# A change to a kernel

A Trainium2 kernel in raw Bass. Each change is traced through the code before it is run; then its result is given, and at the end why.

## The inputs

From the reference program:

~~~python
kernel_name = 'mk_flamingo_gated_d1_seqx_r8_e5e71d'
~~~

The reference program's inputs, by name, type and shape:

~~~text
x: float32 [32, 128, 128]
ctx_2048: float32 [32, 128, 256]
mask_BxS2_fk1: float32 [32, 128]
g_xattn: float32 [1]
g_ffn: float32 [1]
L0_xattn_W_src: float32 [256, 256]
L0_xattn_b_src: float32 [256]
L0_xattn_W_tgt: float32 [128, 128]
L0_xattn_b_tgt: float32 [128]
L0_xattn_W_out: float32 [128, 256]
L0_xattn_b_out: float32 [128]
L0_ffn_router_w: float32 [8, 128]
L0_ffn_w1: float32 [8, 128, 512]
L0_ffn_w2: float32 [8, 512, 128]
~~~

## The kernel

This version passes the check below. Parts that the changes do not touch are left out, as marked.

~~~python
from contextlib import ExitStack
import concourse.bass as bass
from concourse import mybir
F32 = mybir.dt.float32
BF16 = mybir.dt.bfloat16
U32 = mybir.dt.uint32
I32 = mybir.dt.int32
F32R = mybir.dt.float32r
ALU = mybir.AluOpType
ACT = mybir.ActivationFunctionType
AX = mybir.AxisListType
BATCH = 32
T = 128
D = 128
SRC = 256
FCH = SRC // 128
HEADS = 8
HD = D // HEADS
HALF = HEADS // 2
VPAD = 32
EXPERTS = 8
HID = 512
HCH = HID // 128
GROUP = 4
GROUPS = BATCH // GROUP
EPS = 1e-5
SCALE = float(HD) ** -0.5
MASKED = 1e30
LAG_PROJ = 4
LAG_SCORE = 6
LAG_PV = 7
LAG_O = 8
LAG_OUT = 3
LAG_ROUTE = 4
LAG_SEND = 5
STEADY = LAG_SEND
DRAINED = GROUPS + LAG_SEND
ROW = D + 2
CAP = BATCH * T
REGION = CAP + 128
PICKS = 2 * BATCH * T
RING = 8
XRING = 4
LAG_UP = 2
LAG_HT = 3
LAG_DOWN = 4
SLOTS = PICKS // 128 + EXPERTS - 1
SPARE = SLOTS - PICKS // 128
NOWHERE = 1 << 20
SENDS = (range(0, 3), range(3, 6), range(6, 8), range(0))
LATE_MAX = (2,)
def each_step(eng, body):
    for g in range(STEADY):
        for k in range(GROUP):
            body(g, k)
    with eng.Fori(STEADY, GROUPS) as g:
        for k in range(GROUP):
            body(g, k)
    for g in range(GROUPS, DRAINED):
        for k in range(GROUP):
            body(g, k)
def sequence(g, k, lag):
    n = GROUP * g + (k - lag)
    if isinstance(n, int) and not 0 <= n < BATCH:
        return None
    return n
def group(g, lag):
    n = g - lag
    if isinstance(n, int) and not 0 <= n < GROUPS:
        return None
    return n
def outbox(G):
    shared = GROUPS - LAG_ROUTE
    if not isinstance(G, int) or G <= shared:
        return 0, G
    i = (G - shared) % 2
    return i, (G - shared - i) // 2 + (shared if i == 0 else 0)
def each_slot(eng, body):
    for r in range(RING):
        body(0, r)
    with eng.Fori(1, SLOTS // RING) as q:
        for r in range(RING):
            body(q, r)
    for n in range(SLOTS // RING * RING, SLOTS + LAG_DOWN):
        body(n // RING, n % RING)
def slot_of(q, r, lag):
    j = RING * q + (r - lag)
    if isinstance(j, int) and not 0 <= j < SLOTS:
        return None
    return j
def wait(eng, sem, value):
    if not isinstance(value, int) or value > 0:
        eng.wait_ge(sem, value)
def gated_cross_attention_moe(nc, x, ctxT, mask, weights, vectors, w1, w2, ident_c, tables_c,
                              integers_c, rows, picked, out):
    with ExitStack() as stack:
        def sb(name, shape, dt=F32):
            return stack.enter_context(nc.sbuf_tensor(name, shape, dt))
        def bank(name, cols=512):
            return stack.enter_context(nc.psum_tensor(name, [128, cols], F32))
        def sem(name):
            return stack.enter_context(nc.semaphore(name))
        ident = sb("ident", [128, 128])
# ... lines 104 to 130 left out
        w1s = sb("w1s", [128, EXPERTS, HID])
# ... lines 132 to 147 left out
        probT = sb("probT", [128, 2, HEADS, T])
# ... lines 149 to 181 left out
        before = sb("before", [128, EXPERTS], BF16)
# ... lines 183 to 187 left out
        xr = sb("xr", [128, 2, 2, GROUP, ROW])
        total = sb("total", [128, EXPERTS])
        more = sb("more", [128, EXPERTS, BATCH])
        nslots = sb("nslots", [128, EXPERTS])
        upto = sb("upto", [128, EXPERTS, EXPERTS])
        ends = sb("ends", [128, EXPERTS])
        past = sb("past", [128, SLOTS, EXPERTS])
        gone = sb("gone", [128, SLOTS, EXPERTS])
        sexp = sb("sexp", [128, SLOTS])
        sgone = sb("sgone", [128, SLOTS])
        srow = sb("srow", [128, SLOTS])
        slot_row = sb("slot_row", [128, SLOTS], I32)
        slot_exp = sb("slot_exp", [128, SLOTS], I32)
        prow = sb("prow", [128, EXPERTS])
        pad_row = sb("pad_row", [128, EXPERTS], I32)
        w1h = sb("w1h", [128, EXPERTS, HID], F32R)
        w1l = sb("w1l", [128, EXPERTS, HID], F32R)
        xg = sb("xg", [128, RING, ROW])
        xh = sb("xh", [128, XRING, 128], F32R)
        xl = sb("xl", [128, XRING, 128], F32R)
        yo = sb("yo", [128, RING, D])
        hid = probT[:, :, 0:HCH, :]
        hidT = probT[:, :, HCH:2 * HCH, :]
        yb = [half.rearrange("p (g b k d) -> p g b k d", b=GROUP, k=2, d=D)[:, g]
              for half in (w1s[:, :, :].rearrange("p e h -> p (e h)"), maskbc[:, :])
              for g in range(GROUPS // 2)]
        ps_score = [bank("ps_score0"), bank("ps_score1")]
        ps_pT = [bank("ps_pT0"), bank("ps_pT1")]
        ps_xT = bank("ps_xT")
        ps_proj = bank("ps_proj")
        ps_o = bank("ps_o")
        ps_tail = bank("ps_tail")
        ps_y = [ps_proj, ps_o]
        ps_x = [ps_xT, ps_tail]
        s_ident = sem("s_ident")
        s_wts = sem("s_wts")
        s_tables = sem("s_tables")
        s_ints = sem("s_ints")
        s_mask0 = sem("s_mask0")
        s_mask = sem("s_mask")
        s_w1 = sem("s_w1")
        s_ffnw = sem("s_ffnw")
        s_x = sem("s_x")
# ... lines 231 to 273 left out
        s_ln2 = sem("s_ln2")
        s_rs2 = sem("s_rs2")
        s_x2n = sem("s_x2n")
        s_x2Tp = sem("s_x2Tp")
        s_x2nT = sem("s_x2nT")
        s_xr = sem("s_xr")
        s_lg = sem("s_lg")
        s_rt = sem("s_rt")
        s_lexp = sem("s_lexp")
        s_rank = sem("s_rank")
        s_pos = sem("s_pos")
        s_send = [sem(f"s_send{i}") for i in range(2)]
        s_pads = sem("s_pads")
        s_total = sem("s_total")
        s_plan = sem("s_plan")
        s_w1h = sem("s_w1h")
        s_w1l = sem("s_w1l")
        f_load = [sem(f"f_load{i}") for i in range(RING)]
        f_xT = sem("f_xT")
        f_xh = sem("f_xh")
        f_xl = sem("f_xl")
        f_up = sem("f_up")
        f_gelu = sem("f_gelu")
        f_hT = sem("f_hT")
        f_hTs = sem("f_hTs")
        f_down = sem("f_down")
        f_y = sem("f_y")
        f_send = [sem(f"f_send{i}") for i in range(RING)]
        f_settled = sem("f_settled")
        s_yb = [sem(f"s_yb{i}") for i in range(GROUPS)]
        s_y1 = sem("s_y1")
        s_y2 = sem("s_y2")
        s_out = sem("s_out")
        ROUTE = 23
        SELECTED = 18
        STATS = 2 * GROUP
        POS = 5
        SEND = 16 * 2 * GROUP
        PLAN = 16
        PAD_ROWS = 3
        x_v = x.rearrange("b t d -> t b d")
        out_v = out.rearrange("b t d -> t b d")
        picked_v = picked.rearrange("(b t k) d -> t b k d", t=T, k=2)
        mask_v = mask.rearrange("b t -> (b t)").unsqueeze(0)
        M0 = 2 * GROUP * T
        ROWS = (slice(0, 64), slice(64, 128))
        OTHER = (64, 0)
        def flat(ap):
            return ap.rearrange("p a b -> p (a b)")
        def heads(ap):
            return ap.rearrange("p (h s) -> p h s", h=HALF)
        def seqs(ap):
            return ap.rearrange("p (b s) -> p b s", b=GROUP)
        block = stack.enter_context(nc.Block())
        @block.sync
        def _(sp):
            def row_of(at, highest):
                return nc.values_load(
                    at, engines=[mybir.EngineType.SP], min_val=0, max_val=highest,
                    skip_runtime_bounds_check_because="no expert has more than CAP rows, and no "
                    "slot past an expert's last one starts behind SPARE slots of zeros")
            sp.dma_start(xs[:, 0:GROUP, :], x_v[:, 0:GROUP, :]).then_inc(s_x, 16)
            sp.dma_start(ident[:, :], ident_c).then_inc(s_ident, 16)
            sp.dma_start(wts[:, :], weights).then_inc(s_wts, 16)
            sp.dma_start(vecs[:, :], vectors.broadcast_to([128, D + 2])).then_inc(s_wts, 16)
            for b in range(2):
                sp.dma_start(ctxs[:, b, :, :], ctxT[:, b, :, :]).then_inc(s_ctx[b], 16)
            sp.dma_start(maskbc[:, 0:M0], mask_v[:, 0:M0].broadcast_to([128, M0])).then_inc(s_mask0, 16)
            sp.dma_start(tables[:, :], tables_c).then_inc(s_tables, 16)
# ... lines 343 to 348 left out
            def penalise(n, r):
                sp.wait_ge(s_kb, n + 1)
                for h in range(2):
                    sp.dma_start(kblk[OTHER[h]:OTHER[h] + 1, r, HALF * h:HALF * (h + 1), :],
                                 maskrow[:, bass.ds(T * n, T)].unsqueeze(1).broadcast_to([1, HALF, T])
                                 ).then_inc(s_penal[r], 16)
            def loads(g, more=True, experts=False):
                if more:
                    sp.wait_ge(s_x, 16 * (g + 1))
                    sp.dma_start(xs[:, bass.ds(GROUP * (g + 1), GROUP), :],
                                 x_v[:, bass.ds(GROUP * (g + 1), GROUP), :]).then_inc(s_x, 16)
                    wait(sp, s_mask, 16 * (g - 1))
                    sp.dma_start(maskbc[:, bass.ds(GROUP * T * (g + 1), GROUP * T)],
                                 mask_v[:, bass.ds(GROUP * T * (g + 1), GROUP * T)]
                                 .broadcast_to([128, GROUP * T])).then_inc(s_mask, 16)
                for b in range(GROUP):
                    sp.wait_ge(s_proj, GROUP * g + (b - GROUP + 1))
                    sp.dma_start(ctxs[:, b, :, :],
                                 ctxT[:, bass.ds(GROUP * g + b, 1), :, :]
                                 .rearrange("p o c t -> p (o c) t")).then_inc(s_ctx[b], 16)
                    penalise(GROUP * (g - 1) + b, b % 2)
                    if experts:
                        e = EXPERTS // GROUP * b
                        sp.dma_start(w1s[:, e:e + EXPERTS // GROUP, :],
                                     w1[e:e + EXPERTS // GROUP, :, :].rearrange("e d h -> d e h")
                                     ).then_inc(s_w1, 16)
            sp.wait_ge(s_pen, 1)
            loads(1)
# ... lines 377 to 390 left out
            for e in range(EXPERTS):
                r = row_of(pad_row[0:1, e:e + 1], EXPERTS * REGION - 128)
                sp.dma_start(rows[bass.ds(r, 128), :], padrow[:, :]).then_inc(s_pads, 16)
            sp.wait_ge(s_plan, PLAN)
            first = [row_of(slot_row[0:1, r:r + 1], (EXPERTS + 1) * REGION - 128) for r in range(RING)]
# ... lines 396 to 398 left out
            for r in range(RING):
                sp.dma_start(xg[:, r, :], rows[bass.ds(first[r], 128), :]).then_inc(f_load[r], 16)
            def load(j, r):
                at = row_of(slot_row[0:1, j:j + 1] if isinstance(j, int)
                            else slot_row[0:1, bass.ds(j, 1)], (EXPERTS + 1) * REGION - 128)
                sp.wait_ge(f_send[r], 2 * (j - r))
                sp.dma_start(xg[:, r, :], rows[bass.ds(at, 128), :]).then_inc(f_load[r], 16)
            with sp.Fori(1, SLOTS // RING) as q:
                for r in range(RING):
# ... lines 408 to 410 left out
            for r in range(RING):
                sp.wait_ge(f_send[r], 16 * len(range(r, SLOTS, RING)))
            for G in range(GROUPS):
                sp.dma_start(yb[G], picked_v[:, GROUP * G:GROUP * (G + 1), :, :]).then_inc(s_yb[G], 16)
            sp.wait_ge(s_out, 16 * GROUPS)
        @block.gpsimd
        def _(pool):
# ... lines 418 to 422 left out
            def step(g, k):
                G = group(g, 0)
# ... lines 425 to 432 left out
                G = group(g, LAG_OUT)
# ... lines 434 to 447 left out
                G = group(g, LAG_SEND)
# ... lines 449 to 460 left out
                G = group(g, 0)
# ... lines 462 to 472 left out
            def settled():
                carriers.append(None)
                c = len(carriers) % 32
                return nc.gpsimd.tensor_tensor(pscratch[0:1, c:c + 1], minus_half[0:1, 0:1],
                                               minus_half[0:1, 0:1], ALU.add)
            each_step(pool, step)
            def send(j, r):
                pool.wait_ge(f_y, j + 1)
                wait(pool, f_settled, j)
                settled().then_inc(f_settled, 1)
                nc.gpsimd.indirect_dma_start(
                    out=picked, out_offset=bass.IndirectOffsetOnAxis(
                        ap=xg[:, r, D + 1:D + 2].bitcast(I32), axis=0),
                    in_=yo[:, r, :], in_offset=None, bounds_check=bound,
                    oob_is_err=False).then_inc(f_send[r], 16)
            for r in range(RING):
                send(r, r)
# ... lines 490 to 495 left out
        def _(act):
            act.wait_ge(s_wts, 32)
            nc.scalar.activation(tgates[:, :], gates, ACT.Tanh).then_inc(s_gate, 1)
            def normalise(G, seqs_of):
                for b in seqs_of:
                    nc.scalar.activation(
                        xn[:, b, :], xs[:, bass.ds(GROUP * G + b, 1), :].rearrange("p o d -> p (o d)"),
                        ACT.Identity, bias=mr1[:, b:b + 1], scale=rs1[:, b:b + 1]).then_inc(s_xn, 1)
            def step(g, k):
                n = sequence(g, k, LAG_PROJ)
                if n is not None:
                    act.wait_ge(s_xT, n + 1)
                    wait(act, s_proj, n - 1)
                    nc.scalar.activation(xnT[:, (k - LAG_PROJ) % 2, :], ps_xT[:, 0:T],
                                         ACT.Copy).then_inc(s_xnT, 1)
                n = sequence(g, k, LAG_PV)
                if n is not None:
                    r = (k - LAG_PV) % 2
                    wait(act, s_pv, n - 1)
                    for h in range(2):
                        act.wait_ge(s_pT, 2 * n + (h + 1))
                        nc.scalar.activation(flat(probT[:, r, HALF * h:HALF * (h + 1), :]),
                                             ps_pT[h][:, :], ACT.Copy).then_inc(s_pTs, 1)
                G = group(g, LAG_OUT)
                if k == 0 and G is not None:
                    act.wait_ge(s_onTp, G + 1)
                    wait(act, s_oproj, G)
                    nc.scalar.activation(flat(onT[:, :, :]), ps_tail[:, :], ACT.Copy).then_inc(s_onT, 1)
                n = sequence(g, k, LAG_PROJ)
                if n is not None:
# ... lines 526 to 530 left out
                    nc.scalar.activation(
                        vals[:, (k - LAG_PROJ) % 4, :, 0:HD],
                        ps_proj[:, 2 * T:3 * T].rearrange("p (h c) -> p h c", c=HD),
                        ACT.Copy).then_inc(s_v, 1)
                n = sequence(g, k, LAG_SCORE)
                if n is not None:
                    r = (k - LAG_SCORE) % 2
                    for h in range(2):
                        act.wait_ge(s_cen, 2 * n + (h + 1))
                        p = prob[:, r, HALF * h:HALF * (h + 1), :]
                        if h == 1 and k in LATE_MAX:
                            wait(act, s_pT, 2 * (n - 1))
                            for j in range(HALF):
                                last = nc.scalar.activation(
                                    p[:, j, :], ps_score[1][:, j * T:(j + 1) * T], ACT.Exp,
                                    scale=SCALE, bias=nmax[:, r, j:j + 1])
                        else:
                            last = nc.scalar.activation(flat(p), flat(p), ACT.Exp, scale=SCALE)
                        last.then_inc(s_exp, 1)
                G = group(g, LAG_ROUTE)
                if k == 0 and G is not None:
                    act.wait_ge(s_x2Tp, G + 1)
                    wait(act, s_lg, G)
                    nc.scalar.activation(flat(x2nT[:, :, :]), ps_tail[:, :],
                                         ACT.Copy).then_inc(s_x2nT, 1)
                n = sequence(g, k, LAG_PV)
                if n is not None:
                    act.wait_ge(s_pv, n + 1)
                    wait(act, s_o, n)
                    nc.scalar.activation(flat(oT[:, :, :]), ps_o[:, 0:2 * T], ACT.Copy).then_inc(s_oT, 1)
                G = group(g, LAG_ROUTE)
                if k == 2 and G is not None:
# ... lines 563 to 565 left out
                G = group(g, LAG_ROUTE)
                if k == 3 and G is not None:
                    box, used = outbox(G)
                    wait(act, s_send[box], SEND * used)
                    for i in range(2):
                        nc.scalar.activation(xr[:, box, i, :, 0:D], x2n[:, :, :],
                                             ACT.Copy).then_inc(s_xr, 1)
                G = group(g, 0)
                if k == 2 and G is not None:
                    act.wait_ge(s_mr1, G + 1)
                    wait(act, s_xT, GROUP * (G - 1) + 3)
                    normalise(G, range(3))
                if k == 3 and G is not None:
                    wait(act, s_xT, GROUP * G)
                    normalise(G, range(3, GROUP))
            each_step(act, step)
            act.wait_ge(s_w1, 16 * GROUP)
            for e in range(EXPERTS):
                nc.scalar.activation(w1h[:, e, :], w1s[:, e, :], ACT.Copy).then_inc(s_w1h, 1)
            nc.scalar.activation(ascratch[:, :], tgates[:, :], ACT.Gelu)
            def work(q, r):
                j = slot_of(q, r, 0)
                if j is not None:
                    act.wait_ge(f_xT, j + 1)
                    wait(act, f_up, j - XRING + 1)
                    nc.scalar.activation(xh[:, r % XRING, :], ps_x[r % 2][:, 0:128],
                                         ACT.Copy).then_inc(f_xh, 1)
                j = slot_of(q, r, LAG_UP)
                if j is not None:
                    i = (r - LAG_UP) % 2
                    act.wait_ge(f_up, j + 1)
                    wait(act, f_hT, j - 1)
                    nc.scalar.activation(hid[:, i, :, :], heads(ps_score[i][:, :]),
                                         ACT.Gelu).then_inc(f_gelu, 1)
            each_slot(act, work)
            for G in range(GROUPS):
                act.wait_ge(s_y2, G + 1)
                act.dma_start(out_v[:, GROUP * G:GROUP * (G + 1), :],
                              xs[:, GROUP * G:GROUP * (G + 1), :]).then_inc(s_out, 16)
        @block.vector
        def _(dve):
            carriers = []
            def settled():
                carriers.append(None)
                c = len(carriers) % 32
                nc.vector.memset(scratch[:, c:c + 1], 0.0)
            def statistics(G, s, st, mv, ve, nm, done, used):
                wait(dve, used, GROUP * G)
                settled()
                for b in range(GROUP):
                    nc.vector.bn_stats(st[:, b, :], xs[:, bass.ds(GROUP * G + b, 1), :]
                                       .rearrange("p o d -> p (o d)")).then_inc(s, 1)
                dve.wait_ge(s, STATS * G + GROUP)
# ... lines 619 to 640 left out
            def late_setup():
                nc.vector.memset(padrow[:, 0:D], 0.0).then_inc(s_pad0, 1)
                nc.vector.memset(before[:, :], 0.0).then_inc(s_late, 1)
                nc.vector.memset(ones_b[:, :], 1.0).then_inc(s_late, 1)
                nc.vector.memset(rsum[:, :, :], 1.0).then_inc(s_late, 1)
                dve.wait_ge(s_tables, 32)
                dve.wait_ge(s_ints, 16)
                nc.vector.tensor_copy(padrow[:, D:ROW].bitcast(I32), padmeta).then_inc(s_pad0, 1)
                nc.vector.tensor_copy(strict_b[:, :], strict).then_inc(s_late, 1)
                nc.vector.tensor_scalar(regions[:, :], iota8, float(REGION), None, ALU.mult).then_inc(s_late, 1)
                dve.wait_ge(s_late, 5)
                settled()
            def routing(G):
                at = [0]
                def then(ins):
                    at[0] += 1
                    ins.then_inc(s_rt, 1)
                def done(count):
                    dve.wait_ge(s_rt, ROUTE * G + count)
                def per_expert(ap):
                    return ap.unsqueeze(2).broadcast_to([128, GROUP, EXPERTS])
                def first():
                    logits = seqs(ps_tail[:, :])[:, :, 0:EXPERTS]
                    dve.wait_ge(s_lg, G + 1)
# ... lines 665 to 699 left out
                def third():
                    done(17)
                    then(nc.vector.reciprocal(tinv[:, :], tsum[:, :]))
                    done(18)
                    then(nc.vector.tensor_reduce(picks[:, :], sel_b[:, :, :].rearrange("p b e -> p e b"),
                                                 AX.X, ALU.add))
                    done(19)
                    then(nc.vector.tensor_scalar(tw[:, :], tinv[:, :], tgates[:, 1:2], None, ALU.mult))
                    done(21)
                    assert at[0] == 21
                return first, second, third
            def label(G):
                box, used = outbox(G)
                wait(dve, s_send[box], SEND * used)
                nc.vector.tensor_copy(
                    xr[:, box, :, :, D + 1].bitcast(I32),
                    dest[:, bass.ds(GROUP * G, GROUP), :].rearrange("p b k -> p k b")).then_inc(s_rt, 1)
                dve.wait_ge(s_rt, ROUTE * G + 21)
                nc.vector.tensor_tensor(
                    xr[:, box, :, :, D].rearrange("p k b -> p b k"), topp[:, :, :],
                    tw[:, :].unsqueeze(2).broadcast_to([128, GROUP, 2]), ALU.mult).then_inc(s_rt, 1)
                dve.wait_ge(s_rt, ROUTE * G + ROUTE)
            def place_picks(G):
                dve.wait_ge(s_rank, G + 1)
                nc.vector.tensor_tensor(
                    place[:, :, :], ps_tail[:, 0:GROUP * EXPERTS].rearrange("p (b e) -> p b e", b=GROUP),
                    regions[:, :].unsqueeze(1).broadcast_to([128, GROUP, EXPERTS]),
                    ALU.add).then_inc(s_pos, 1)
            def position(G):
# ... lines 729 to 739 left out
                nc.vector.tensor_copy(posi[:, box, :, :], pos[:, :, :]).then_inc(s_pos, 1)
            def plan():
                at = [0]
                def then(ins):
                    at[0] += 1
                    ins.then_inc(s_plan, 1)
                    dve.wait_ge(s_plan, at[0])
                dve.wait_ge(s_total, 1)
                then(nc.vector.tensor_copy(total[:, :], ps_tail[:, 0:EXPERTS]))
                then(nc.vector.tensor_tensor(prow[:, :], total[:, :], regions[:, :], ALU.add))
                then(nc.vector.tensor_copy(pad_row[:, :], prow[:, :]))
                then(nc.vector.tensor_scalar(srow[:, 0:BATCH], iota[:, 0:BATCH], 128.0, None, ALU.mult))
                then(nc.vector.tensor_tensor(
                    more[:, :, :], total[:, :].unsqueeze(2).broadcast_to([128, EXPERTS, BATCH]),
                    srow[:, 0:BATCH].unsqueeze(1).broadcast_to([128, EXPERTS, BATCH]), ALU.is_gt))
                then(nc.vector.tensor_reduce(nslots[:, :], more[:, :, :], AX.X, ALU.add))
                then(nc.vector.tensor_tensor(
                    upto[:, :, :], below,
                    nslots[:, :].unsqueeze(1).broadcast_to([128, EXPERTS, EXPERTS]), ALU.mult))
                then(nc.vector.tensor_reduce(ends[:, :], upto[:, :, :], AX.X, ALU.add))
                then(nc.vector.tensor_tensor(
                    past[:, :, :], iota[:, 0:SLOTS].unsqueeze(2).broadcast_to([128, SLOTS, EXPERTS]),
                    ends[:, :].unsqueeze(1).broadcast_to([128, SLOTS, EXPERTS]), ALU.is_ge))
                then(nc.vector.tensor_tensor(
                    gone[:, :, :], past[:, :, :],
                    nslots[:, :].unsqueeze(1).broadcast_to([128, SLOTS, EXPERTS]), ALU.mult))
                then(nc.vector.tensor_reduce(sexp[:, :], past[:, :, :], AX.X, ALU.add))
                then(nc.vector.tensor_reduce(sgone[:, :], gone[:, :, :], AX.X, ALU.add))
                then(nc.vector.tensor_tensor(srow[:, :], iota[:, 0:SLOTS], sgone[:, :], ALU.subtract))
                then(nc.vector.tensor_scalar(sgone[:, :], srow[:, :], 128.0, None, ALU.mult))
                then(nc.vector.scalar_tensor_tensor(slot_row[:, :], sexp[:, :], float(REGION),
                                                    sgone[:, :], ALU.mult, ALU.add))
                then(nc.vector.tensor_scalar(slot_exp[:, :], sexp[:, :], float(EXPERTS - 1), None,
                                             ALU.min))
                assert at[0] == PLAN
            parts = []
            def step(g, k):
# ... lines 777 to 801 left out
                if n is not None:
                    r = (k - LAG_SCORE) % 2
                    wait(dve, s_pT, 2 * (n - 1))
                    for h in range(2):
# ... lines 806 to 810 left out
                        else:
                            nc.vector.tensor_tensor(
                                prob[:, r, HALF * h:HALF * (h + 1), :], heads(ps_score[h][:, :]),
                                rowmax[:, r, HALF * h:HALF * (h + 1)].unsqueeze(2)
                                .broadcast_to([128, HALF, T]), ALU.subtract).then_inc(s_cen, 1)
                if k == 3 and group(g, LAG_ROUTE) is not None:
                    parts[2]()
# ... lines 818 to 834 left out
                G = group(g, LAG_ROUTE)
# ... lines 836 to 839 left out
                G = group(g, LAG_OUT)
                if k == 3 and G is not None:
# ... lines 842 to 845 left out
                    for b in range(GROUP):
                        nc.vector.tensor_scalar(
                            x2n[:, b, :],
                            xs[:, bass.ds(GROUP * G + b, 1), :].rearrange("p o d -> p (o d)"),
                            nm2[:, b:b + 1], rs2[:, b:b + 1], ALU.add, ALU.mult).then_inc(s_x2n, 1)
                G = group(g, 0)
# ... lines 852 to 854 left out
                G = group(g, LAG_OUT)
                if k == 1 and G is not None:
                    dve.wait_ge(s_oproj, G + 1)
                    wait(dve, s_xo, GROUP * G + GROUP)
                    x4 = xs[:, bass.ds(GROUP * G, GROUP), :]
                    nc.vector.tensor_tensor(x4, seqs(ps_tail[:, :]), x4, ALU.add).then_inc(s_x2, 1)
                    dve.wait_ge(s_x2, G + 1)
                    statistics(G, s_st2, st2, mv2, ve2, nm2, (s_nm2, s_ln2), s_x2n)
                G = group(g, LAG_ROUTE)
                if k == 2 and G is not None:
                    parts[:] = routing(G)
                    parts[0]()
                if isinstance(g, int) and (g, k) == (0, 1):
                    early_setup()
                if isinstance(g, int) and (g, k) == (1, 0):
                    late_setup()
            each_step(dve, step)
            plan()
            for e in range(EXPERTS):
                dve.wait_ge(s_w1h, e + 1)
                nc.vector.tensor_tensor(w1l[:, e, :], w1s[:, e, :], w1h[:, e, :].bitcast(F32),
                                        ALU.subtract).then_inc(s_w1l, 1)
            def work(q, r):
                j = slot_of(q, r, 0)
                if j is not None:
                    dve.wait_ge(f_xh, j + 1)
                    wait(dve, f_up, j - XRING + 1)
                    nc.vector.tensor_tensor(xl[:, r % XRING, :], ps_x[r % 2][:, 0:128],
                                            xh[:, r % XRING, :].bitcast(F32),
                                            ALU.subtract).then_inc(f_xl, 1)
                j = slot_of(q, r, LAG_HT)
                if j is not None:
                    i = (r - LAG_HT) % 2
                    dve.wait_ge(f_hT, j + 1)
                    wait(dve, f_down, j - 1)
                    nc.vector.tensor_copy(hidT[:, i, :, :], heads(ps_pT[i][:, :])).then_inc(f_hTs, 1)
                j = slot_of(q, r, LAG_DOWN)
                if j is not None:
                    i = (r - LAG_DOWN) % RING
                    dve.wait_ge(f_down, j + 1)
                    wait(dve, f_send[i], 2 * (j - i))
                    nc.vector.tensor_scalar(yo[:, i, :], ps_y[i % 2][:, 0:D], xg[:, i, D:D + 1], None,
                                            ALU.mult).then_inc(f_y, 1)
            each_slot(dve, work)
            for G in range(GROUPS):
                x4 = xs[:, GROUP * G:GROUP * (G + 1), :]
                dve.wait_ge(s_yb[G], 16)
                nc.vector.tensor_tensor(x4, x4, yb[G][:, :, 0, :], ALU.add).then_inc(s_y1, 1)
                dve.wait_ge(s_y1, G + 1)
                nc.vector.tensor_tensor(x4, x4, yb[G][:, :, 1, :], ALU.add).then_inc(s_y2, 1)
        @block.tensor
        def _(pe):
            pe.wait_ge(s_setup, 1)
            nc.tensor.matmul(ps_tail[:, 0:D], bval.broadcast_to([128, 128]), wout_g[:, 1, :],
                             start=True, stop=True).then_inc(s_bias, 1)
            pe.wait_ge(s_ident, 16)
            def step(g, k):
                n = sequence(g, k, LAG_PROJ)
                if n is not None:
                    pe.wait_ge(s_xn, n + 1)
                    wait(pe, s_xnT, n)
                    nc.tensor.transpose(ps_xT[:, 0:T], xn[:, (k - LAG_PROJ) % GROUP, :],
                                        ident[:, :]).then_inc(s_xT, 1)
                n = sequence(g, k, LAG_SCORE)
                if n is not None:
                    r = (k - LAG_SCORE) % 2
                    if isinstance(n, int) and n == 0:
                        pe.wait_ge(s_ones, 2)
                    pe.wait_ge(s_q, 2 * n + 2)
                    pe.wait_ge(s_penal[r], 16 * (n - r) + 32)
                    for h in range(2):
                        wait(pe, s_exp if h == 1 and (k - 1) % GROUP in LATE_MAX else s_cen,
                             2 * n + (h - 1))
                        nc.tensor.matmul(ps_score[h][:, :], qT[:, r, h, :],
                                         flat(kblk[:, r, HALF * h:HALF * (h + 1), :]),
                                         start=True, stop=True).then_inc(s_sc, 1)
                G = group(g, LAG_OUT)
                if k == 0 and G is not None:
                    pe.wait_ge(s_on, GROUP * G + GROUP)
                    wait(pe, s_pos, POS * (G - 2) + 1)
                    for b in range(GROUP):
                        last = nc.tensor.transpose(ps_tail[:, b * T:(b + 1) * T], on[:, b, :], ident[:, :])
                    last.then_inc(s_onTp, 1)
                n = sequence(g, k, LAG_O)
                if n is not None:
                    pe.wait_ge(s_oT, n + 1)
                    for h in range(2):
                        last = nc.tensor.transpose(ps_o[:, h * T:(h + 1) * T], oT[:, h, :], ident[:, :])
                    last.then_inc(s_o, 1)
                n = sequence(g, k, LAG_PV)
                if n is not None:
                    r = (k - LAG_PV) % 2
                    for h in range(2):
                        pe.wait_ge(s_exp, 2 * n + (h + 1))
                        wait(pe, s_pTs, 2 * n + (h - 1))
                        for j in range(HALF):
                            last = nc.tensor.transpose(ps_pT[h][:, j * T:(j + 1) * T],
                                                       prob[:, r, HALF * h + j, :], ident[:, :])
                        last.then_inc(s_pT, 1)
                n = sequence(g, k, LAG_PROJ)
                if n is not None:
# ... lines 956 to 967 left out
                    nc.tensor.matmul(ps_proj[:, 3 * T:4 * T], xnT[:, r, :], wout_g[:, 0, :],
                                     start=True, stop=True).then_inc(s_proj, 1)
                G = group(g, LAG_ROUTE)
                if k == 0 and G is not None:
                    pe.wait_ge(s_x2n, GROUP * G + GROUP)
                    pe.wait_ge(s_onT, min(G + 2, GROUPS) if isinstance(G, int) else G + 2)
                    wait(pe, s_pos, POS * (G - 1) + 1)
                    for b in range(GROUP):
                        last = nc.tensor.transpose(ps_tail[:, b * T:(b + 1) * T], x2n[:, b, :], ident[:, :])
                    last.then_inc(s_x2Tp, 1)
                G = group(g, LAG_OUT)
                if k == 1 and G is not None:
                    pe.wait_ge(s_onT, G + 1)
                    wait(pe, s_x2nT, G)
                    for b in range(GROUP):
                        last = nc.tensor.matmul(ps_tail[:, b * D:(b + 1) * D], onT[:, b, :],
                                                wout_g[:, 1, :], start=True, stop=True)
                    last.then_inc(s_oproj, 1)
                G = group(g, LAG_ROUTE)
                if k == 2 and G is not None:
                    pe.wait_ge(s_x2nT, G + 1)
                    wait(pe, s_x2, min(G + 2, GROUPS) if isinstance(G, int) else G + 2)
                    wait(pe, s_pos, POS * (G - 1) + 1)
                    for b in range(GROUP):
                        last = nc.tensor.matmul(ps_tail[:, b * 128:(b + 1) * 128], x2nT[:, b, :],
                                                router, start=True, stop=True)
                    last.then_inc(s_lg, 1)
                n = sequence(g, k, LAG_PV)
                if n is not None:
                    r = (k - LAG_PV) % 2
                    if isinstance(n, int) and n == 0:
                        pe.wait_ge(s_pool0, 1)
                    pe.wait_ge(s_pTs, 2 * n + 2)
                    pe.wait_ge(s_v, n + 1)
                    wait(pe, s_on, n)
                    for h in range(HEADS):
                        q = h % HALF
                        last = nc.tensor.matmul(
                            ps_o[VPAD * q:VPAD * (q + 1), (h // HALF) * T:(h // HALF + 1) * T],
                            vals[:, (k - LAG_PV) % 4, h, :], probT[:, r, h, :], start=True, stop=True)
                    last.then_inc(s_pv, 1)
                G = group(g, LAG_ROUTE)
                if k == 3 and G is not None:
                    pe.wait_ge(s_rt, ROUTE * G + SELECTED)
                    if isinstance(G, int) and G == 0:
                        pe.wait_ge(s_late, 5)
                    nc.tensor.matmul(ps_tail[:, 0:GROUP * EXPERTS], strict_b[:, :], flat(sel_b[:, :, :]),
                                     start=True, stop=False)
                    for b in range(GROUP - 1):
                        left = GROUP - 1 - b
                        nc.tensor.matmul(
                            ps_tail[:, EXPERTS * (b + 1):EXPERTS * GROUP], ones_b[:, :],
                            sel_b[:, b, :].unsqueeze(1).broadcast_to([128, left, EXPERTS]),
                            start=False, stop=False)
                    nc.tensor.matmul(ps_tail[:, 0:GROUP * EXPERTS], ones_b[:, :],
                                     before[:, :].unsqueeze(1).broadcast_to([128, GROUP, EXPERTS]),
                                     start=False, stop=True).then_inc(s_rank, 1)
            each_step(pe, step)
            pe.wait_ge(s_pos, POS * GROUPS)
            nc.tensor.matmul(ps_tail[:, 0:EXPERTS], ones_b[:, :], before[:, :], start=True,
                             stop=True).then_inc(s_total, 1)
            pe.wait_ge(s_ffnw, 16 * EXPERTS)
            pe.wait_ge(s_w1l, EXPERTS)
            pe.wait_ge(s_plan, PLAN)
            def experts_of(first, count):
                at = (slot_exp[0:1, first:first + count] if isinstance(first, int)
                      else slot_exp[0:1, bass.ds(first, count)])
                _, values = nc.values_load_multi_w_load_instructions(
                    at, engines=[mybir.EngineType.PE], min_val=0, max_val=EXPERTS - 1,
                    skip_runtime_bounds_check_because="the plan takes the minimum with the last expert")
                return [bass.ds(v, 1) for v in values]
            turn = {}
            def work(q, r):
                if r == 0:
                    first = RING * q - LAG_DOWN if not isinstance(q, int) or q > 0 else 0
                    count = RING - LAG_UP + LAG_DOWN
                    if isinstance(q, int):
                        count = min(RING * q + RING - LAG_UP, SLOTS) - first
                    turn["experts"] = experts_of(first, count)
                    turn["first"] = 0 if isinstance(q, int) and q == 0 else -LAG_DOWN
                def expert(lag):
                    return turn["experts"][r - lag - turn["first"]]
                j = slot_of(q, r, 0)
                if j is not None:
                    pe.wait_ge(f_load[r], 2 * (j - r) + 16)
                    wait(pe, f_xl, j - 1)
                    nc.tensor.transpose(ps_x[r % 2][:, 0:128], xg[:, r, 0:D], ident[:, :]).then_inc(f_xT, 1)
                j = slot_of(q, r, LAG_UP)
                if j is not None:
                    i = (r - LAG_UP) % 2
                    e = expert(LAG_UP)
                    pe.wait_ge(f_xl, j + 1)
                    wait(pe, f_gelu, j - 1)
                    for a, w, first in ((xh, w1h, True), (xl, w1h, False), (xh, w1l, False)):
                        last = nc.tensor.matmul(ps_score[i][:, :], a[:, (r - LAG_UP) % XRING, :],
                                                w[:, e, :].rearrange("p o h -> p (o h)"),
                                                start=first, stop=(w is w1l))
                    last.then_inc(f_up, 1)
                j = slot_of(q, r, LAG_HT)
                if j is not None:
                    i = (r - LAG_HT) % 2
                    pe.wait_ge(f_gelu, j + 1)
                    wait(pe, f_hTs, j - 1)
                    for c in range(HCH):
                        last = nc.tensor.transpose(ps_pT[i][:, c * 128:(c + 1) * 128], hid[:, i, c, :],
                                                   ident[:, :])
                    last.then_inc(f_hT, 1)
                j = slot_of(q, r, LAG_DOWN)
                if j is not None:
                    i = (r - LAG_DOWN) % 2
                    e = expert(LAG_DOWN)
                    pe.wait_ge(f_hTs, j + 1)
                    wait(pe, f_y, j - 1)
                    for c in range(HCH):
                        last = nc.tensor.matmul(ps_y[i][:, 0:D], hidT[:, i, c, :],
                                                w2s[:, e, c, :].rearrange("p o d -> p (o d)"),
                                                start=(c == 0), stop=(c == HCH - 1))
                    last.then_inc(f_down, 1)
            each_slot(pe, work)
def kernel(x, ctx_2048, mask_BxS2_fk1, g_xattn, g_ffn, L0_xattn_W_src, L0_xattn_b_src,
           L0_xattn_W_tgt, L0_xattn_b_tgt, L0_xattn_W_out, L0_xattn_b_out, L0_ffn_router_w,
           L0_ffn_w1, L0_ffn_w2):
    import numpy as np
    import concourse.bacc as bacc
    from concourse.bass_utils import run_bass_kernel_spmd
    router = np.zeros((128, 128), np.float32)
    router[:, :EXPERTS] = np.asarray(L0_ffn_router_w).T
    ctx = np.asarray(ctx_2048)
    b_src, b_tgt, b_out = (np.asarray(a) for a in (L0_xattn_b_src, L0_xattn_b_tgt, L0_xattn_b_out))
    def chunks(a):
        return np.concatenate([a[:128], a[128:]], axis=1)
    dest = np.arange(PICKS, dtype=np.int32).reshape(BATCH, T, 2).transpose(1, 0, 2).reshape(T, -1)
    arrays = {
# ... lines 1101 to 1109 left out
        "tables_c": np.concatenate([
            np.kron(np.eye(HEADS), np.ones((HD, 1))), np.tile(np.arange(SLOTS + EXPERTS), (128, 1)),
            np.triu(np.ones((128, 128)), 1),
            np.tile(np.tril(np.ones((EXPERTS, EXPERTS))).reshape(1, -1), (128, 1))],
            axis=1).astype(np.float32),
        "integers_c": np.concatenate([dest, np.tile(np.array([0, NOWHERE], np.int32), (128, 1))], axis=1),
    }
    nc = bacc.Bacc("TRN2", target_bir_lowering=False, num_devices=1)
    arrays = {k: np.ascontiguousarray(a) for k, a in arrays.items()}
    args = {k: nc.dram_tensor(k, a.shape, mybir.dt.from_np(a.dtype), kind="ExternalInput").ap()
            for k, a in arrays.items()}
    out = nc.dram_tensor("out", [BATCH, T, D], F32, kind="ExternalOutput").ap()
    rows = nc.dram_tensor("rows", [(EXPERTS + 1) * REGION, ROW], F32, kind="Internal").ap()
    picked = nc.dram_tensor("picked", [PICKS, D], F32, kind="Internal").ap()
# ... lines 1124 to 1127 left out
~~~

## The check

Each version is built for the chip and then run in the instruction-level simulator with its race detector on. The run must end, and the outputs must be finite and agree with the reference within bounds. A version can fail by a data race, a semaphore race, a deadlock, NaN or inf, wrong values, a read of memory that it has not written, or a refusal by the build. The simulator fills memory that was never written with NaN and refuses most reads of bytes that still belong to an earlier tile.

## Change 1, to the kernel above

~~~diff
--- before.py
+++ after.py
@@ -41,9 +41,8 @@
 PICKS = 2 * BATCH * T
 RING = 8
 XRING = 4
-LAG_UP = 2
-LAG_HT = 3
-LAG_DOWN = 4
+LAG_UP = 1
+LAG_DOWN = 2
 SLOTS = PICKS // 128 + EXPERTS - 1
 SPARE = SLOTS - PICKS // 128
 NOWHERE = 1 << 20
@@ -200,14 +199,11 @@
         slot_exp = sb("slot_exp", [128, SLOTS], I32)
         prow = sb("prow", [128, EXPERTS])
         pad_row = sb("pad_row", [128, EXPERTS], I32)
-        w1h = sb("w1h", [128, EXPERTS, HID], F32R)
-        w1l = sb("w1l", [128, EXPERTS, HID], F32R)
         xg = sb("xg", [128, RING, ROW])
-        xh = sb("xh", [128, XRING, 128], F32R)
-        xl = sb("xl", [128, XRING, 128], F32R)
+        xt = sb("xt", [128, XRING, 128])
+        w1c = sb("w1c", [128, 2, HID])
         yo = sb("yo", [128, RING, D])
         hid = probT[:, :, 0:HCH, :]
-        hidT = probT[:, :, HCH:2 * HCH, :]
         yb = [half.rearrange("p (g b k d) -> p g b k d", b=GROUP, k=2, d=D)[:, g]
               for half in (w1s[:, :, :].rearrange("p e h -> p (e h)"), maskbc[:, :])
               for g in range(GROUPS // 2)]
@@ -286,16 +282,12 @@
         s_pads = sem("s_pads")
         s_total = sem("s_total")
         s_plan = sem("s_plan")
-        s_w1h = sem("s_w1h")
-        s_w1l = sem("s_w1l")
         f_load = [sem(f"f_load{i}") for i in range(RING)]
         f_xT = sem("f_xT")
-        f_xh = sem("f_xh")
-        f_xl = sem("f_xl")
+        f_xt = sem("f_xt")
+        f_w1 = sem("f_w1")
         f_up = sem("f_up")
         f_gelu = sem("f_gelu")
-        f_hT = sem("f_hT")
-        f_hTs = sem("f_hTs")
         f_down = sem("f_down")
         f_y = sem("f_y")
         f_send = [sem(f"f_send{i}") for i in range(RING)]
@@ -324,6 +316,13 @@
             return ap.rearrange("p (h s) -> p h s", h=HALF)
         def seqs(ap):
             return ap.rearrange("p (b s) -> p b s", b=GROUP)
+        def experts_of(engine, first, count):
+            at = (slot_exp[0:1, first:first + count] if isinstance(first, int)
+                  else slot_exp[0:1, bass.ds(first, count)])
+            _, values = nc.values_load_multi_w_load_instructions(
+                at, engines=[engine], min_val=0, max_val=EXPERTS - 1,
+                skip_runtime_bounds_check_because="the plan takes the minimum with the last expert")
+            return [bass.ds(v, 1) for v in values]
         block = stack.enter_context(nc.Block())
         @block.sync
         def _(sp):
@@ -579,22 +578,19 @@
                     wait(act, s_xT, GROUP * G)
                     normalise(G, range(3, GROUP))
             each_step(act, step)
-            act.wait_ge(s_w1, 16 * GROUP)
-            for e in range(EXPERTS):
-                nc.scalar.activation(w1h[:, e, :], w1s[:, e, :], ACT.Copy).then_inc(s_w1h, 1)
             nc.scalar.activation(ascratch[:, :], tgates[:, :], ACT.Gelu)
             def work(q, r):
                 j = slot_of(q, r, 0)
                 if j is not None:
                     act.wait_ge(f_xT, j + 1)
                     wait(act, f_up, j - XRING + 1)
-                    nc.scalar.activation(xh[:, r % XRING, :], ps_x[r % 2][:, 0:128],
-                                         ACT.Copy).then_inc(f_xh, 1)
+                    nc.scalar.activation(xt[:, r % XRING, :], ps_x[r % 2][:, 0:128],
+                                         ACT.Copy).then_inc(f_xt, 1)
                 j = slot_of(q, r, LAG_UP)
                 if j is not None:
                     i = (r - LAG_UP) % 2
                     act.wait_ge(f_up, j + 1)
-                    wait(act, f_hT, j - 1)
+                    wait(act, f_down, j - 1)
                     nc.scalar.activation(hid[:, i, :, :], heads(ps_score[i][:, :]),
                                          ACT.Gelu).then_inc(f_gelu, 1)
             each_slot(act, work)
@@ -870,24 +866,19 @@
                     late_setup()
             each_step(dve, step)
             plan()
-            for e in range(EXPERTS):
-                dve.wait_ge(s_w1h, e + 1)
-                nc.vector.tensor_tensor(w1l[:, e, :], w1s[:, e, :], w1h[:, e, :].bitcast(F32),
-                                        ALU.subtract).then_inc(s_w1l, 1)
+            dve.wait_ge(s_w1, 16 * GROUP)
+            turn = {}
             def work(q, r):
                 j = slot_of(q, r, 0)
+                if r == 0 and j is not None:
+                    first = RING * q
+                    count = min(RING, SLOTS - first) if isinstance(q, int) else RING
+                    turn["experts"] = experts_of(mybir.EngineType.DVE, first, count)
                 if j is not None:
-                    dve.wait_ge(f_xh, j + 1)
-                    wait(dve, f_up, j - XRING + 1)
-                    nc.vector.tensor_tensor(xl[:, r % XRING, :], ps_x[r % 2][:, 0:128],
-                                            xh[:, r % XRING, :].bitcast(F32),
-                                            ALU.subtract).then_inc(f_xl, 1)
-                j = slot_of(q, r, LAG_HT)
-                if j is not None:
-                    i = (r - LAG_HT) % 2
-                    dve.wait_ge(f_hT, j + 1)
-                    wait(dve, f_down, j - 1)
-                    nc.vector.tensor_copy(hidT[:, i, :, :], heads(ps_pT[i][:, :])).then_inc(f_hTs, 1)
+                    wait(dve, f_up, j - 1)
+                    nc.vector.tensor_copy(
+                        w1c[:, r % 2, :],
+                        w1s[:, turn["experts"][r], :].rearrange("p o h -> p (o h)")).then_inc(f_w1, 1)
                 j = slot_of(q, r, LAG_DOWN)
                 if j is not None:
                     i = (r - LAG_DOWN) % RING
@@ -1027,15 +1018,7 @@
             nc.tensor.matmul(ps_tail[:, 0:EXPERTS], ones_b[:, :], before[:, :], start=True,
                              stop=True).then_inc(s_total, 1)
             pe.wait_ge(s_ffnw, 16 * EXPERTS)
-            pe.wait_ge(s_w1l, EXPERTS)
             pe.wait_ge(s_plan, PLAN)
-            def experts_of(first, count):
-                at = (slot_exp[0:1, first:first + count] if isinstance(first, int)
-                      else slot_exp[0:1, bass.ds(first, count)])
-                _, values = nc.values_load_multi_w_load_instructions(
-                    at, engines=[mybir.EngineType.PE], min_val=0, max_val=EXPERTS - 1,
-                    skip_runtime_bounds_check_because="the plan takes the minimum with the last expert")
-                return [bass.ds(v, 1) for v in values]
             turn = {}
             def work(q, r):
                 if r == 0:
@@ -1043,43 +1026,35 @@
                     count = RING - LAG_UP + LAG_DOWN
                     if isinstance(q, int):
                         count = min(RING * q + RING - LAG_UP, SLOTS) - first
-                    turn["experts"] = experts_of(first, count)
+                    turn["experts"] = experts_of(mybir.EngineType.PE, first, count)
                     turn["first"] = 0 if isinstance(q, int) and q == 0 else -LAG_DOWN
                 def expert(lag):
                     return turn["experts"][r - lag - turn["first"]]
                 j = slot_of(q, r, 0)
                 if j is not None:
                     pe.wait_ge(f_load[r], 2 * (j - r) + 16)
-                    wait(pe, f_xl, j - 1)
+                    wait(pe, f_xt, j - 1)
                     nc.tensor.transpose(ps_x[r % 2][:, 0:128], xg[:, r, 0:D], ident[:, :]).then_inc(f_xT, 1)
                 j = slot_of(q, r, LAG_UP)
                 if j is not None:
                     i = (r - LAG_UP) % 2
-                    e = expert(LAG_UP)
-                    pe.wait_ge(f_xl, j + 1)
+                    pe.wait_ge(f_xt, j + 1)
+                    pe.wait_ge(f_w1, j + 1)
                     wait(pe, f_gelu, j - 1)
-                    for a, w, first in ((xh, w1h, True), (xl, w1h, False), (xh, w1l, False)):
-                        last = nc.tensor.matmul(ps_score[i][:, :], a[:, (r - LAG_UP) % XRING, :],
-                                                w[:, e, :].rearrange("p o h -> p (o h)"),
-                                                start=first, stop=(w is w1l))
+                    for c in range(HCH):
+                        last = nc.tensor.matmul(
+                            ps_score[i][:, c * 128:(c + 1) * 128],
+                            w1c[:, i, c * 128:(c + 1) * 128],
+                            xt[:, (r - LAG_UP) % XRING, :], start=True, stop=True)
                     last.then_inc(f_up, 1)
-                j = slot_of(q, r, LAG_HT)
-                if j is not None:
-                    i = (r - LAG_HT) % 2
-                    pe.wait_ge(f_gelu, j + 1)
-                    wait(pe, f_hTs, j - 1)
-                    for c in range(HCH):
-                        last = nc.tensor.transpose(ps_pT[i][:, c * 128:(c + 1) * 128], hid[:, i, c, :],
-                                                   ident[:, :])
-                    last.then_inc(f_hT, 1)
                 j = slot_of(q, r, LAG_DOWN)
                 if j is not None:
                     i = (r - LAG_DOWN) % 2
                     e = expert(LAG_DOWN)
-                    pe.wait_ge(f_hTs, j + 1)
+                    pe.wait_ge(f_gelu, j + 1)
                     wait(pe, f_y, j - 1)
                     for c in range(HCH):
-                        last = nc.tensor.matmul(ps_y[i][:, 0:D], hidT[:, i, c, :],
+                        last = nc.tensor.matmul(ps_y[i][:, 0:D], hid[:, i, c, :],
                                                 w2s[:, e, c, :].rearrange("p o d -> p (o d)"),
                                                 start=(c == 0), stop=(c == HCH - 1))
                     last.then_inc(f_down, 1)
~~~

### Trace

1. The hunks, in order.
 - Constants: `LAG_UP` 2→1, `LAG_DOWN` 4→2, `LAG_HT` removed.
 - SBUF: `w1h`, `w1l`, `xh`, `xl` and the alias `hidT` go; `xt [128,4,128]` and `w1c [128,2,512]`, both F32, come.
 - Semaphores: `s_w1h`, `s_w1l`, `f_xh`, `f_xl`, `f_hT`, `f_hTs` go; `f_xt`, `f_w1` come.
 - `experts_of` becomes shared and takes an engine.
 - ACT: the `w1h` loop and its `s_w1` wait go; the copy of `ps_x` writes `xt`; the Gelu waits on `f_down`.
 - DVE: the `w1l` loop goes; `s_w1` is awaited; a register-indexed copy `w1s`→`w1c` replaces the `xl` and `hidT` work.
 - PE: the `s_w1l` wait goes; four fp32 matmuls write `ps_score[i]`; the hidden transposes into `ps_pT` go; the down matmuls read `hid`.

2. Is the arithmetic still the same function? `ps_x` holds `xg` transposed, [D, tokens], and `xt` copies it. A matmul gives `lhsT.T @ rhs`, so `w1c[:, i, c*128:(c+1)*128]` against `xt` gives [128 hidden, 128 tokens] in columns c*128 onward. `heads` splits 512 columns into 4×128, so after Gelu `hid[:, i, c, :]` is hidden chunk c by tokens. This is what the old `hidT` held after its transpose. The down matmul uses it as stationary with `w2s[:, e, c, :]`, giving [tokens, D]. Layout and chunk order match, and plain F32 replaces the split F32R product, so precision is not reduced.

3. Four matmuls, each `start=True, stop=True`, go to one bank. Does a later start harm an earlier chunk? The Trainium skill's PSUM page says `first_mm` clears bits and not data across the bank. Each chunk is a one-matmul group over its own 128 columns, and nothing accumulates afterwards, so chunk 0's data survives chunks 1 to 3. Each output is 512 bytes, within one bank, with matching F32 operands from SBUF.

4. Trip counts. `SLOTS` = 64+7 = 71 and `SLOTS // RING` = 8. The bodies are q=0, the loop q=1..7, then n = 64..72. At n=70 the copy and transpose serve slot 70, at n=71 the up serves slot 70, at n=72 the down serves slot 70. All engines take their last slot.

5. PE expert indices.
 - q=0: first 0, count min(7,71)=7, `turn["first"]`=0; at r=7 the down index is 5.
 - Loop: first 8q-2, count 8-1+2=9, index r-2+2=r, at most 7.
 - q=8: first 62, count min(71,71)-62=9; index 0 is slot 62, which is n=64's j.
 - q=9: first 70, count min(79,71)-70=1; index 0 is slot 70.
 No index leaves its list or `slot_exp`.

6. DVE expert indices. q=0 loads slots 0..7; the loop loads 8q..8q+7; q=8 loads count min(8,7)=7, and r=7 has j=71, which `slot_of` makes None. At q=9, r=0 the slot is 72, so `if r == 0 and j is not None` skips the load. `turn["experts"][r]` is always present. The values are capped at 7 by the plan's `ALU.min`.

7. May DVE's load read `slot_exp` before its own write lands? The Trainium skill's VectorE page warns that same-engine read-after-write needs a semaphore. `then` does `dve.wait_ge(s_plan, at[0])` after every plan instruction, the sixteenth being the `slot_exp` write. That wait precedes every load. `w1s` comes from four DMAs of 16, and `dve.wait_ge(s_w1, 16 * GROUP)` asks for 64, the full count; an earlier DMA's partial completion cannot meet it.

8. `w1c` ring. DVE writes `w1c[:, r % 2]` for slot j after `f_up` ≥ j-1, so slots through j-2 have been multiplied. Slot 2 waits for 1, slot 9 for 8, slot 70 for 69. PE reads index (r-1)%2; at r=0 that is 1 and j=8q-1 is odd. It waits `f_w1` ≥ j+1. Both directions are covered.

9. `xt` ring of 4. ACT writes r%4 for slot j after `f_up` ≥ j-3, so slot j-4 is finished. PE reads (r-1)%4 after `f_xt` ≥ j+1; at r=0 the index is 3, agreeing with 8q-1. The bank `ps_x[r % 2]` is rewritten after `f_xt` ≥ j-1, when slot j-2 has been copied; DVE no longer reads that bank, so ACT's count suffices.

10. `hid` and `ps_score`. Gelu of slot j waits `f_up` ≥ j+1 and `f_down` ≥ j-1, so the down of slot j-2, reader of the same half, is complete. PE rewrites `ps_score[i]` after `f_gelu` ≥ j-1, so Gelu j-2 has read it. Down waits `f_gelu` ≥ j+1. `ps_y` is rewritten after `f_y` ≥ j-1. No two engines share a bank unordered here.

11. Did the removed `s_w1l` wait order the end of attention? It used to place PE after all ACT and DVE steps. DVE is now covered by `s_plan`. ACT is covered for up and Gelu because slot 0's up waits `f_xt` ≥ 1, which follows ACT's steps. Only the first transposes come earlier, into `ps_xT` and `ps_tail`. ACT's printed `ps_tail` copies raise `s_onT` and `s_x2nT`, both awaited by PE before oproj and router. ACT's `ps_xT` copy raises `s_xnT`; PE's projection lines are partly left out, but its printed matmul consumes that `xnT`, and the later attention chain (`s_v`, `s_exp`, `s_pTs`) also follows that copy on ACT's FIFO. PE waited for `s_pTs` of sequence 31, which ACT raises after the last `ps_xT` copy. That orders the bank. ACT's lines 563 to 565 are left out.

12. `yb` for groups 0 to 3 lies over `w1s`, and `w1s` is now read until slot 70. Can the gather overwrite it early? SP waits every `f_send[r]` to its full count, including slot 70 on r=6. That send waits `f_y` ≥ 71, which DVE raises after `f_down` ≥ 71, itself after PE's up of slot 70 waited `f_w1` ≥ 71. All 71 `w1s` reads are finished by then, with no reliance on queue order.

13. Deadlock. At step j, PE's up of j-1 needs ACT's copy in step j-1 and DVE's `w1c` copy in step j-1. DVE reaches the latter after its output of slot j-4, which needs PE's down from step j-2, and `f_up` ≥ j-2, also from PE step j-2. PE's down of j-2 needs Gelu j-2 from ACT step j-1, which needs the up from PE step j-1 and the down of j-4. `f_y` ≥ j-3 comes from DVE step j-2. Every dependence points to an earlier PE step or to ACT and DVE work which that step released. With j=0 to 2 the nonpositive waits vanish. The ring of 8 is safe as well: load j needs send j-8, whose down was in PE step j-6.

14. Legality. The copy is SBUF to SBUF, [128,512] to [128,512], all starting at partition 0, with one input, so no two-input quadrant hazard. The DVE output index (r-2)%8 at r=0 is 6, and `2 * (j - i)` = 2*(8q-8) is 16 per earlier use. Space shrinks: 32 KiB of `w1h` and `w1l` go, against 6 KiB for `xt` and `w1c`. `mybir.EngineType.DVE` in the load helper is a new name there; DVE is the engine's internal name, and register-indexed DVE operands already occur in `xs[:, bass.ds(...)]`.

15. Weighing. No fault follows from the printed lines. The riskiest new access is the late read of `w1s` under `yb`, closed by `sp.wait_ge(f_send[r], 16 * len(range(r, SLOTS, RING)))` with the `f_w1` chain. What remains is the build's handling of register loads on DVE and the left-out lines. The forecast is a pass.

Verdict before the run: it passes the check (chance of passing: 90 in 100).

### Result

The version passed the check. It also gave the right result on a Trainium2 chip.

## Why change 1 passed

A near version was refused by the build:

~~~text
AssertionError: a register-held lhsT / LDWEIGHTS address is not supported with float32 operands
  line 875, in gated_cross_attention_moe: @block.tensor
  line 1048, in _: each_slot(pe, work)
  line 79, in each_slot: body(0, r)
  line 1032, in work: last = nc.tensor.matmul(
~~~

From that version to this one (the hunks that bear on the fault; 3 others are left out):

~~~diff
--- before.py
+++ after.py
@@ -202,4 +202,5 @@
         xg = sb("xg", [128, RING, ROW])
         xt = sb("xt", [128, XRING, 128])
+        w1c = sb("w1c", [128, 2, HID])
         yo = sb("yo", [128, RING, D])
         hid = probT[:, :, 0:HCH, :]
@@ -285,4 +286,5 @@
         f_xT = sem("f_xT")
         f_xt = sem("f_xt")
+        f_w1 = sem("f_w1")
         f_up = sem("f_up")
         f_gelu = sem("f_gelu")
@@ -858,5 +867,17 @@
             each_step(dve, step)
             plan()
+            dve.wait_ge(s_w1, 16 * GROUP)
+            turn = {}
             def work(q, r):
+                j = slot_of(q, r, 0)
+                if r == 0 and j is not None:
+                    first = RING * q
+                    count = min(RING, SLOTS - first) if isinstance(q, int) else RING
+                    turn["experts"] = experts_of(mybir.EngineType.DVE, first, count)
+                if j is not None:
+                    wait(dve, f_up, j - 1)
+                    nc.vector.tensor_copy(
+                        w1c[:, r % 2, :],
+                        w1s[:, turn["experts"][r], :].rearrange("p o h -> p (o h)")).then_inc(f_w1, 1)
                 j = slot_of(q, r, LAG_DOWN)
                 if j is not None:
@@ -1026,11 +1039,11 @@
                 if j is not None:
                     i = (r - LAG_UP) % 2
-                    e = expert(LAG_UP)
                     pe.wait_ge(f_xt, j + 1)
+                    pe.wait_ge(f_w1, j + 1)
                     wait(pe, f_gelu, j - 1)
                     for c in range(HCH):
                         last = nc.tensor.matmul(
                             ps_score[i][:, c * 128:(c + 1) * 128],
-                            w1s[:, e, c * 128:(c + 1) * 128].rearrange("p o h -> p (o h)"),
+                            w1c[:, i, c * 128:(c + 1) * 128],
                             xt[:, (r - LAG_UP) % XRING, :], start=True, stop=True)
                     last.then_inc(f_up, 1)
~~~

The expert number is a run-time value, and change 1 swaps the operands of the up projection so that the weights become the stationary one. The near version put the register there: `w1s[:, e, c * 128:(c + 1) * 128]` as float32 `lhsT`. The message states the rule: "a register-held lhsT / LDWEIGHTS address is not supported with float32 operands". The rule comes from the message.

This version moves the register to a DVE read, `w1s[:, turn["experts"][r], :]`, which copies the slot's expert into `w1c[:, r % 2, :]`. The matmul's stationary operand is then `w1c[:, i, c * 128:(c + 1) * 128]`, fixed when the code is built.

In the starting kernel the stationary operand was `a[:, (r - LAG_UP) % XRING, :]`, fixed too, while the register sat in the moving operand `w[:, e, :]`. The down matmul still does that with `w2s[:, e, c, :]`.

The copy needs two orders of its own. `pe.wait_ge(f_w1, j + 1)` puts it before the matmuls, and `wait(dve, f_up, j - 1)` keeps slot j from overwriting a half that slot j-2 is still using. What happens without either wait is not run.

The trace in hindsight. The forecast was right. Step 8 decided the new ring: slots 2, 9 and 70 wait for `f_up` of 1, 8 and 69, and PE waits for `f_w1` of j+1. Step 12 closed the reuse of `w1s` by `yb`.

The gap is in steps 3 and 14. They checked dtype, memory and partitions, but never whether the stationary address is fixed or register-held, which is the very thing the near version broke.

Step 11 named unseen ACT lines and left them open. The pass settles its doubt for the simulator, and settles step 14's doubt that the build takes register loads on `mybir.EngineType.DVE`.

To carry over. When a change swaps the stationary and moving operands of a float32 matmul whose weights are picked by a run-time index, check which operand now holds the register address: the build refused it in `lhsT` and took it in the moving operand. If a copy to a fixed buffer is put in between, check the wait on each side of that copy.
